# A change to a kernel

A Trainium2 kernel in raw Bass. Each change is traced through the code before it is run; then its result is given, and at the end why.

## The inputs

From the reference program:

~~~python
kernel_name = 'mk_sandwich_d1_jaxref_r8_4fcaf9'
~~~

The reference program's inputs, by name, type and shape:

~~~text
L0_attn_x: float32 [32, 256, 128]
L0_attn_in_proj_w: float32 [128, 512]
L0_attn_conv_w: float32 [256, 1, 3]
L0_attn_conv_b: float32 [256]
L0_attn_x_proj_w: float32 [256, 288]
L0_attn_dt_proj_w: float32 [256, 256]
L0_attn_dt_proj_b: float32 [256]
L0_attn_out_proj_w: float32 [256, 128]
L0_attn_A_log: float32 [256, 16]
L0_attn_D_param: float32 [256]
L0_ffn_gate_w: float32 [16, 128]
L0_ffn_Wg: float32 [16, 256, 128]
L0_ffn_Wu: float32 [16, 256, 128]
L0_ffn_Wd: float32 [16, 128, 256]
L0_ffn_Ws_g: float32 [256, 128]
L0_ffn_Ws_u: float32 [256, 128]
L0_ffn_Ws_d: float32 [128, 256]
~~~

## The kernel

This version passes the check below. Parts that the changes do not touch are left out, as marked.

~~~python
from contextlib import ExitStack
import numpy as np
import concourse.bass as bass
from concourse import mybir
F32 = mybir.dt.float32
BF16 = mybir.dt.bfloat16
ALU = mybir.AluOpType
ACT = mybir.ActivationFunctionType
AX = mybir.AxisListType
P = 128
# ... lines 11 to 16 stand in the diff
    TILES = TOK // P
    DI = a["w_z"].shape[1]
    H2 = DI // P
    NG = DI // 64
    NSP = 8
    PAIRS = B // 2
    N = 2 * S
    CH = N // P
    STEPS = H2 * 4
    ITEMS = 2 * STEPS
# ... lines 27 to 33 stand in the diff
        def sem(name, ctx=top):
            return ctx.enter_context(nc.semaphore(name))
        X = sb("X", [P, TILES, DM])
        ident = sb("ident", [P, P])
        stats = sb("stats", [P, TILES, 6])
        mv = sb("mv", [P, TILES, 2])
        lnv = sb("lnv", [P, TILES])
        rstd = sb("rstd", [P, TILES])
# ... lines 42 to 56 stand in the diff
            return ctx.enter_context(nc.sbuf_tensor(name, shape, dt))
        def sem(name):
            return ctx.enter_context(nc.semaphore(name))
        w_z = sb("w_z", [P, DI])
# ... lines 61 to 85 stand in the diff
        w_xdT = dup[:, 1, 1, 0, 0, :].rearrange("p (k n) -> p k n", k=2)
        w_dt = dup[:, 1, 1, 0, 1, :].rearrange("p (k n) -> p k n", k=2)
# ... lines 88 to 95 stand in the diff
        SMALL = 16 * len(small)
        x_in = [sem(f"x_in{i}") for i in range(4)]
        w_loaded = sem("w_loaded")
        conv_loaded = sem("conv_loaded")
        id_zero = sem("id_zero")
        id_ready = sem("id_ready")
# ... lines 102 to 104 left out
        decay_ready = sem("decay_ready")
        wc_ready = sem("wc_ready")
        skip_ready = sem("skip_ready")
        wp_ready = sem("wp_ready")
        wd_ready = sem("wd_ready")
        stats_ready = sem("stats_ready")
        mv_ready = sem("mv_ready")
        ln_ready = sem("ln_ready")
        rstd_ready = sem("rstd_ready")
# ... lines 114 to 125 stand in the diff
        mp_free = sem("mp_free")
# ... lines 127 to 143 stand in the diff
        BEFORE = (CONV0, CONV1, DELTA0, DELTA1, BC, Z0, Z1)
        before = BEFORE.index
        def place(n, stage):
            if is_at(n, 0):
                return 9 + stage - (stage > OUT)
            if is_at(n, PAIRS - 1):
                return 8 * n + 6
            return 8 * n + 8 + stage
        def over_pairs(eng, body):
            body(0, 0, 0, True, False)
            with eng.Fori(0, (PAIRS - 4) // 2) as j:
                body(2 * j + 1, 1, j, False, False)
                body(2 * j + 2, 0, j + 1, False, False)
            for n in range(PAIRS - 3, PAIRS):
# ... lines 158 to 167 stand in the diff
                if not (isinstance(no, int) and no == 0):
                    pe.wait_ge(mp_free, no)
                u = uz[:, 1 - par, 2:4, :]
                if stage in (CONV0, CONV1):
                    h = stage - CONV0
                    for tap in range(3):
                        last = nc.tensor.matmul(mp[:].rearrange("p (b t) -> p b t", b=2),
                                                w_conv[:, tap, h * P:(h + 1) * P],
                                                xhT[:, bass.ds(2 * m, 2), tap:tap + S], start=(tap == 0), stop=(tap == 2))
                elif stage in (Z0, Z1):
                    h = stage - Z0
                    last = nc.tensor.matmul(mp[:].rearrange("p (b t) -> p b t", b=2),
                                            w_z[:, h * P:(h + 1) * P],
                                            xhT[:, bass.ds(2 * m, 2), 1:S + 1], start=True, stop=True)
                elif stage in (DELTA0, DELTA1):
                    h = stage - DELTA0
                    pe.wait_ge(silu_done, m + 1)
                    for c in range(2):
                        last = nc.tensor.matmul(mp[:], w_delta[:, c, h * P:(h + 1) * P], u[:, c, :],
# ... lines 187 to 193 stand in the diff
                pe.wait_ge(gate_done, 2 * m + 2)
                for c in range(CH):
                    for h in range(H2):
                        last = nc.tensor.matmul(mp[:, c * DM:(c + 1) * DM], uz[:, par, h, c * P:(c + 1) * P],
                                                w_out[:, h, :], start=(h == 0), stop=(h == 1))
                last.then_inc(mp_ready, 1)
# ... lines 200 to 214 stand in the diff
                    if n >= 4:
                        pe.wait_ge(tp_free, n - 3)
                    for c in range(CH):
                        last = nc.tensor.transpose(tp[:, n % 4, c * P:(c + 1) * P], xh[:, n % 4, c, :], ident[:])
                    last.then_inc(tp_ready, 1)
            pe.wait_ge(id_ready, 1)
# ... lines 221 to 224 left out
            pe.wait_ge(tp_free, 1)
            project(CONV0, 0, 0, before(CONV0))
            project(CONV1, 0, 0, before(CONV1))
            for c in range(2):
                for r in range(2):
                    last = nc.tensor.matmul(wp[:, c, 0:DI], w_xdT[:, r, c * P:(c + 1) * P], w_dt[:, r, :],
                                            start=(r == 0), stop=(r == 1))
            last.then_inc(wp_ready, 1)
            pe.wait_ge(wd_ready, 1)
# ... lines 234 to 239 stand in the diff
            project(Z1, 0, 0, before(Z1))
            turn(3)
# ... lines 242 to 259 stand in the diff
                        sums(n, par, s - 1)
                    no = place(n, s)
                    if s == OUT:
                        if not first:
                            output(n - 1, 1 - par, no)
                    elif s in (CONV0, CONV1):
                        if not is_at(n, PAIRS - 2, PAIRS - 1):
                            project(s, n + 2, par, no)
                    elif not last:
# ... lines 269 to 296 stand in the diff
                    h = stage - CONV0
                    last = nc.scalar.activation(uz[:, 1 - par, 2 + h, :], mp[:], ACT.Identity, bias=conv_b[:, h:h + 1])
                elif stage in (Z0, Z1):
# ... lines 300 to 335 stand in the diff
                act.wait_ge(ln_ready, part + 1)
                nc.scalar.activation(rstd[:, t0:t1], lnv[:, t0:t1], ACT.Exp, scale=-0.5).then_inc(rstd_ready, 1)
            def turned(q):
                for n in range(QP * q, QP * q + QP):
                    act.wait_ge(tp_ready, n + 1)
                    nc.scalar.activation(xhT[:, 2 * n:2 * n + 2, 1:S + 1], tp[:, n % 4, :].rearrange("p (b t) -> p b t", b=2),
                                         ACT.Copy).then_inc(tp_free, 1)
            for tile, name in small:
                act.dma_start(tile, a[name]).then_inc(w_loaded, 16)
            act.dma_start(conv_rows, a["conv_w"].unsqueeze(0).broadcast_to([P, 3, DI])).then_inc(conv_loaded, 16)
            act.wait_ge(eps_ready, 1)
            inverse(0, 0, QT)
            act.wait_ge(decay_ready, 1)
            nc.scalar.activation(decay[:], decay[:], ACT.Exp).then_inc(exp_ready, 1)
# ... lines 350 to 353 left out
            act.wait_ge(mp_free, 2)
            nc.scalar.activation(uz[:, 1, 2:4, :], uz[:, 1, 2:4, :], ACT.Silu).then_inc(silu_done, 1)
            act.wait_ge(wp_ready, 1)
            nc.scalar.activation(w_delta[:], wp[:, :, 0:DI], ACT.Copy).then_inc(wd_ready, 1)
            nc.scalar.preload_act_table_set(LOG_EXP)
# ... lines 359 to 383 stand in the diff
                            act.wait_ge(mp_free, 8 * n + 6)
                            nc.scalar.activation(uz[:, par, 0:2, :], uz[:, par, 0:2, :], ACT.Silu).then_inc(silu_done, 1)
                        else:
                            evacuate(CONV1, n + 1, 1 - par, 8 if first else 8 * n + 7)
                            act.wait_ge(mp_free, 9 if first else 8 * n + 8)
                            nc.scalar.activation(uz[:, par, :, :], uz[:, par, :, :], ACT.Silu).then_inc(silu_done, 1)
                        nc.scalar.preload_act_table_set(LOG_EXP)
                    elif s == OUT + 1:
                        if not first:
                            evacuate(OUT, n - 1, 1 - par, no)
                    elif s == CONV0 + 1:
                        if not is_at(n, PAIRS - 2, PAIRS - 1):
                            evacuate(CONV0, n + 2, par, no)
# ... lines 397 to 440 stand in the diff
                    if i in (0, 8):
                        pool.wait_ge(dup_in[par][h], 64 * uses + 64)
                    if i == 0:
                        pool.wait_ge(b_in[par], 32 * uses + 32)
                    if i % 2 == 0 and not (first and i < RING):
                        pool.wait_ge(sum_done, STEPS * n + (i - RING) // 2 + 1)
# ... lines 447 to 473 stand in the diff
                    dve.wait_ge(silu_done, n + 2)
                nc.vector.tensor_tensor(uz[:, par, h, :], yp[:], uz[:, par, h, :], ALU.mult).then_inc(gate_done, 1)
            def statistics(t0, t1):
                for t in range(t0, t1):
                    nc.vector.bn_stats(stats[:, t, :], X[:, t, :]).then_inc(stats_ready, 1)
                for t in range(t0, t1):
                    dve.wait_ge(stats_ready, t + 1)
                    nc.vector.bn_aggr(mv[:, t, :], stats[:, t, :]).then_inc(mv_ready, 1)
            def norm(q):
                for n in range(QP * q, QP * q + QP):
                    if n >= 4:
                        dve.wait_ge(tp_ready, n - 3)
                    for c in range(CH):
                        t = CH * n + c
                        nc.vector.tensor_scalar(xh[:, n % 4, c, :], X[:, t, :], mv[:, t, 0:1], rstd[:, t:t + 1],
                                                ALU.subtract, ALU.mult).then_inc(xh_ready, 1)
            nc.vector.memset(eps[:], EPS).then_inc(eps_ready, 1)
# ... lines 491 to 503 stand in the diff
            dve.wait_ge(exp_ready, 1)
            nc.vector.tensor_scalar(decay[:], decay[:], -1.0, None, ALU.mult).then_inc(decay_ready, 1)
            for i in range(1, 4):
                dve.wait_ge(x_in[i], 16)
# ... lines 508 to 576 stand in the diff
                spread(2 * j + 2, 0, j + 1)
                spread(2 * j + 3, 1, j + 1)
# ... lines 579 to 585 stand in the diff
    FH = F // P
    PAIRS, N, CH = B // 2, 2 * S, 2 * S // P
    GB = P // E
    GROUPS = B // GB
    SLOTS = E * CAP
    EG = SLOTS // P
    Y = O
    with ExitStack() as ctx:
        def sb(name, shape, dt=F32, c=ctx):
            return c.enter_context(nc.sbuf_tensor(name, shape, dt))
        def ps(name, shape, c):
            return c.enter_context(nc.psum_tensor(name, shape, F32))
        def sems(c, *names):
            return [c.enter_context(nc.semaphore(n)) for n in names]
# ... lines 600 to 616 left out
        with ExitStack() as c:
# ... lines 618 to 630 left out
            tp, lp, yp = ps("tp3", [P, N], c), ps("lp3", [P, N], c), ps("yp3", [P, N], c)
# ... lines 632 to 644 left out
            soft, exp_done, sc_ready, turned_s, found, taken, spread, expanded, w_expanded, sl_ready, sl_out = sems(
# ... lines 646 to 649 left out
            so_ready, mo_ready, lo_ready, ro_ready, on_ready = sems(c, "so_ready", "mo_ready", "lo_ready", "ro_ready", "on_ready")
            sx_ready, mx_ready, lx_ready, rx_ready, x_ready = sems(c, "sx_ready", "mx_ready", "lx_ready", "rx_ready", "x_ready")
# ... lines 652 to 662 left out
            def _(sp):
                for tile, name in ((gate_wT, "gate_wT"), (wsgT, "wsgT"), (wsuT, "wsuT"), (wsdT, "wsdT")):
                    sp.dma_start(tile[:], a[name]).then_inc(wf_loaded, 16)
            @block.gpsimd
            def _(pool):
                nc.gpsimd.memset(mask_e[:], 0.0).then_inc(ones_set, 1)
                nc.gpsimd.memset(mask_b[:], 1.0).then_inc(ones_set, 1)
                nc.gpsimd.iota(i_t[:], pattern=[[1, S]], base=0, channel_multiplier=0).then_inc(iota_ready, 1)
                nc.gpsimd.iota(i_p[:], pattern=[[P, 2]], base=0, channel_multiplier=1).then_inc(iota_ready, 1)
                pool.wait_ge(ones_set, 2)
                nc.gpsimd.affine_select(out=mask_b[:], in_=mask_b[:], compare_op=ALU.is_ge, fill=0.0, base=0,
                                        pattern=[[-E, GB]], channel_multiplier=1).then_inc(masks_ready, 1)
                pool.wait_ge(masks_ready, 1)
                nc.gpsimd.affine_select(out=mask_b[:], in_=mask_b[:], compare_op=ALU.is_ge, fill=0.0, base=E - 1,
                                        pattern=[[E, GB]], channel_multiplier=-1).then_inc(masks_ready, 1)
                for n in range(GB):
                    if n:
# ... lines 680 to 689 stand in the diff
                                            best[:, g].unsqueeze(1).broadcast_to([P, E, CAP]), ALU.mult).then_inc(w_expanded, 1)
            @block.scalar
            def _(act):
                def inverse(g, mvt, r, l, ready, l_ready, r_ready):
                    act.wait_ge(ready, 2 * g + 2)
                    nc.scalar.activation(lno[:, l, bass.ds(g * GT, GT)], mvt[:, bass.ds(g * GT, GT), 1], ACT.Ln,
                                         scale=1.0 / P, bias=eps[:, 0:1]).then_inc(l_ready, 1)
                    act.wait_ge(l_ready, g + 1)
                    nc.scalar.activation(r[:, bass.ds(g * GT, GT)], lno[:, l, bass.ds(g * GT, GT)], ACT.Exp,
                                         scale=-0.5).then_inc(r_ready, 1)
# ... lines 700 to 938 left out
        XG = sb("XG", [P, E, B, CAP])
# ... lines 940 to 957 left out
def is_at(n, *values):
    return isinstance(n, int) and n in values
def gather(nc, XG, normed, idx_x, pick_b, col_t, load_weights, k):
    E, B, CAP = XG.shape[1:]
    SLOTS, GB, DM = E * CAP, pick_b.shape[1], k["DM"]
    with ExitStack() as c:
        def sb(name, shape, dt=F32):
            return c.enter_context(nc.sbuf_tensor(name, shape, dt))
# ... lines 966 to 970 left out
        xp = c.enter_context(nc.psum_tensor("xp", [P, 2, SLOTS], F32))
# ... lines 972 to 1022 left out
            def middle(n, par):
                act.wait_ge(rest_ready, n + 1)
                if not is_at(n, 0, 1):
                    act.wait_ge(xp_ready, n - 1)
                nc.scalar.activation(x_lo[:, par:par + 1, 0], xt[:, bass.ds(n, 1)], ACT.Copy).then_inc(mid_ready, 1)
# ... lines 1028 to 1066 left out
            def low(n, par):
                pool.wait_ge(mid_ready, n + 1)
                nc.gpsimd.tensor_tensor(x_lo[:, par:par + 1, 1], xt[:, bass.ds(n, 1)], x_lo[:, par:par + 1, 0], ALU.subtract
                                        ).then_inc(low_ready, 1)
# ... lines 1071 to 1082 left out
def run_experts(nc, XG, XO, first_out, weights, w_in, load_weights):
    E, B, CAP = XG.shape[1:]
    wg, wu, wd = weights
    FH = wd.shape[2]
    CB = B // 2
    M = CB * CAP
    DM = wd.shape[3]
    BT = P // CAP
    EP = P // CAP
    with ExitStack() as c:
        def sb(name, shape):
            return c.enter_context(nc.sbuf_tensor(name, shape, F32))
# ... lines 1095 to 1097 left out
        dp = c.enter_context(nc.psum_tensor("dpx", [P, 2, M], F32))
# ... lines 1099 to 1182 left out
def scatter(nc, X, Y, made, row_t, slot_i, slot_w, eps, out_v, k):
    S, DM, TILES = k["S"], k["DM"], k["TILES"]
    B, EG = k["B"], len(made)
# ... lines 1186 to 1188 left out
    DE = EG // 2
    AE = EG - DE
    slot_ib, slot_wb = (v[:].rearrange("p e g b -> p e (g b)") for v in (slot_i, slot_w))
    with ExitStack() as c:
        def sb(name, shape):
            return c.enter_context(nc.sbuf_tensor(name, shape, F32))
# ... lines 1195 to 1198 left out
        mean, lnv, rstd, shift = [sb(n, [P, TILES]) for n in ("mean5", "lnv5", "rstd5", "shift5")]
        yp = c.enter_context(nc.psum_tensor("yss", [P, 2, 512], F32))
# ... lines 1201 to 1248 left out
        def _(dve):
            def places(n, par):
                if not is_at(n, 0, 1):
                    dve.wait_ge(yp_ready, n - 1)
                for e in range(DE):
                    ins = nc.vector.tensor_scalar(put[:, par, e, :], row_t[:], slot_ib[:, e, bass.ds(n, 1)],
# ... lines 1255 to 1287 left out
            def add(g):
# ... lines 1289 to 1325 left out
def lay_out(inputs):
    i = {n.removeprefix("L0_"): np.asarray(v) for n, v in inputs.items()}
    DI, E, F, D = i["attn_out_proj_w"].shape[0], *i["ffn_Wg"].shape
    def rows(w):
        return np.ascontiguousarray(w.reshape(-1, P, w.shape[1]).transpose(1, 0, 2))
    wx = i["attn_x_proj_w"]
    bc = np.concatenate([wx[:, DI + 16:DI + 32], wx[:, DI:DI + 16]], 1)
    return {
        "x": np.ascontiguousarray(i["attn_x"]),
        "w_u": np.ascontiguousarray(i["attn_in_proj_w"][:, 0:DI]),
        "w_z": np.ascontiguousarray(i["attn_in_proj_w"][:, DI:]),
        "conv_w": np.ascontiguousarray(i["attn_conv_w"][:, 0, :].T),
# ... lines 1338 to 1344 stand in the diff
        "dskip": np.ascontiguousarray(i["attn_D_param"].reshape(-1, P).T),
        "gate_wT": np.ascontiguousarray(i["ffn_gate_w"].T),
        "wgT": np.ascontiguousarray(i["ffn_Wg"].transpose(2, 0, 1)),
        "wuT": np.ascontiguousarray(i["ffn_Wu"].transpose(2, 0, 1)),
        "wdT": np.ascontiguousarray(i["ffn_Wd"].reshape(E, D, F // P, P).transpose(3, 0, 2, 1)),
# ... lines 1350 to 1353 left out
~~~

## The check

Each version is built for the chip and then run in the instruction-level simulator with its race detector on. The run must end, and the outputs must be finite and agree with the reference within bounds. A version can fail by a data race, a semaphore race, a deadlock, NaN or inf, wrong values, a read of memory that it has not written, or a refusal by the build. The simulator fills memory that was never written with NaN and refuses most reads of bytes that still belong to an earlier tile. The race detector takes semaphore waits and drains, with what follows from them, as order. Queue order serves between TensorE's matmuls and transposes, except in the row-tile case below; on another engine it does not order a compute instruction's write after an earlier compute instruction's read, whatever the distance. It also counts as data races, when nothing orders them, two engines on one PSUM bank and 32-partition quadrant, reads included; two matmuls from different row tiles of one tiling mode into one bank and quadrant; and two Pool instructions in which different Q7 cores both read or both write the same 16 partitions, the cores being counted from each operand's start partition. A wait on an engine's compute instruction covers its earlier compute instructions. Most reads of SBUF or PSUM bytes last written under another tensor's name are refused, padding included.

## Change 1, to the kernel above

~~~diff
--- before.py
+++ after.py
@@ -11,6 +11,7 @@
 EPS = 1e-5
 LOG = "natural_log"
 LOG_EXP = "natural_log_exp_and_others"
+FAR = 3e38
 def build(nc, a, out):
     B, S, DM = a["x"].shape
     TOK = B * S
@@ -27,7 +28,7 @@
     SPI = 2
     x_v = a["x"].rearrange("b (c p) d -> p (b c) d", p=P)
     out_v = out.rearrange("b (c p) d -> p (b c) d", p=P)
-    b_rows = nc.dram_tensor("b_rows", (2, 16, N), F32, kind="Internal").ap()
+    bc_rows = nc.dram_tensor("bc_rows", (2, 32, N), F32, kind="Internal").ap()
     with ExitStack() as top:
         def sb(name, shape, dt=F32, ctx=top):
             return ctx.enter_context(nc.sbuf_tensor(name, shape, dt))
@@ -42,15 +43,17 @@
         eps = sb("eps", [P, 1])
         xhT = sb("xhT", [P, B, S + 2])
         O = xhT[:, :, 0:S].rearrange("p b (c d) -> p b c d", d=DM)
-        mamba(nc, a, X, xhT, O, ident, stats, mv, lnv, rstd, eps, x_v, b_rows,
+        x_back = [sem(f"x_back{i}") for i in range(2)]
+        mamba(nc, a, X, xhT, O, ident, stats, mv, lnv, rstd, eps, x_v, bc_rows, x_back,
               dict(B=B, S=S, DM=DM, TILES=TILES, DI=DI, H2=H2, NG=NG, NSP=NSP, PAIRS=PAIRS, N=N,
                    CH=CH, STEPS=STEPS, ITEMS=ITEMS, SPI=SPI))
-        experts(nc, a, X, O, xhT, ident, eps, out_v, dict(B=B, S=S, DM=DM, TILES=TILES))
-def mamba(nc, a, X, xhT, O, ident, stats, mv, lnv, rstd, eps, x_v, b_rows, k):
+        experts(nc, a, X, O, xhT, ident, eps, out_v, x_back, dict(B=B, S=S, DM=DM, TILES=TILES))
+def mamba(nc, a, X, xhT, O, ident, stats, mv, lnv, rstd, eps, x_v, bc_rows, x_back, k):
     B, S, DM, TILES, DI, H2, NG = (k[n] for n in ("B", "S", "DM", "TILES", "DI", "H2", "NG"))
     NSP, PAIRS, N, CH, STEPS, ITEMS, SPI = (
         k[n] for n in ("NSP", "PAIRS", "N", "CH", "STEPS", "ITEMS", "SPI"))
     RING = 8
+    LAG = 4
     SP1 = S + 2
     with ExitStack() as ctx:
         def sb(name, shape, dt=F32):
@@ -61,25 +64,25 @@
         w_conv = sb("w_conv", [P, 3, DI])
         conv_b = sb("conv_b", [P, H2])
         w_delta = sb("w_delta", [P, 2, DI])
-        w_bc = sb("w_bc", [P, 2, P])
+        w_bc = sb("w_bc", [P, 2, 32])
         dt_b = sb("dt_b", [P, H2])
         w_out = sb("w_out", [P, 2, DM])
         decay = sb("decay", [P, NG * NSP])
         dskip = sb("dskip", [P, H2])
+        neg_ident = sb("neg_ident", [P, P])
         skip_diag = sb("skip_diag", [P, H2, P])
         fold = sb("fold", [P, 64])
-        pick = sb("pick", [P, NSP, P], BF16)
         uz = sb("uz", [P, 2, 4, N])
         dd = sb("dd", [P, 2, H2, N])
-        relux, absx = dd[:, 0], dd[:, 1]
-        onep = sb("onep", [P, H2, N])
+        delta, absx = dd[:, 0], dd[:, 1]
+        relux = sb("relux", [P, H2, N])
+        logx = sb("logx", [P, H2, N])
         dup = sb("dup", [P, 2, 2, H2, 2, N])
-        bcf = sb("bcf", [P, N])
-        c3 = sb("c3", [P, 2, N], BF16)
+        bcf = sb("bcf", [32, N])
         b_dup = sb("b_dup", [P, 2, NSP, N])
+        c_dup = X[:].rearrange("p (k t) d -> p k (t d)", k=2).rearrange("p k (s n) -> p k s n", s=NSP)
         states = sb("states", [P, RING, SPI, N])
-        da = ctx.enter_context(nc.psum_tensor("da", [P, 2, SPI, N], F32))
-        cb = ctx.enter_context(nc.psum_tensor("cb", [P, SPI, N], F32))
+        da = ctx.enter_context(nc.psum_tensor("da", [P, 3, SPI, N], F32))
         yp = ctx.enter_context(nc.psum_tensor("yp", [P, N], F32))
         mp = ctx.enter_context(nc.psum_tensor("mp", [P, N], F32))
         xh = dup[:, 1, 0].rearrange("p h g (c d) -> p (h g) c d", d=DM)
@@ -88,8 +91,8 @@
         w_rest = dup[:, 1, 1, 1].rearrange("p g n -> p (g n)")
         w_u = w_rest[:, 0:DI]
         conv_rows = w_rest[:, DI:4 * DI].rearrange("p (k n) -> p k n", k=3)
-        tp = da[:].rearrange("p k s n -> p (k s) n")
-        wp = cb
+        tp = da[:, 0:2].rearrange("p k s n -> p (k s) n")
+        wp = da[:, 2]
         QT, QP = TILES // 4, PAIRS // 4
         small = [(w_u, "w_u"), (w_z[:], "w_z"), (conv_b[:], "conv_b"), (w_xdT, "w_xdT"), (w_dt, "w_dt"),
                  (w_bc[:], "w_bc"), (dt_b[:], "dt_b"), (w_out[:], "w_out"), (decay[:], "a_log"), (dskip[:], "dskip")]
@@ -114,12 +117,11 @@
         xh_ready = sem("xh_ready")
         tp_ready = sem("tp_ready")
         tp_free = sem("tp_free")
-        da_zeroed = sem("da_zeroed")
         da_ready = sem("da_ready")
         dbu_ready = sem("dbu_ready")
         scan_done = sem("scan_done")
-        hc_ready = sem("hc_ready")
-        cb_ready = sem("cb_ready")
+        hc_dve = sem("hc_dve")
+        hc_pool = sem("hc_pool")
         sum_done = sem("sum_done")
         gate_done = sem("gate_done")
         mp_ready = sem("mp_ready")
@@ -127,17 +129,15 @@
         silu_done = sem("silu_done")
         sp_exp = sem("sp_exp")
         sp_one = sem("sp_one")
-        sp_ready = sem("sp_ready")
+        sp_log = sem("sp_log")
         sp_lost = sem("sp_lost")
-        sp_fixed = sem("sp_fixed")
+        sp_sum = sem("sp_sum")
+        far_set = sem("far_set")
         delta_ready = sem("delta_ready")
-        du_ready = [sem(f"du_ready{h}") for h in range(H2)]
-        c_hi = sem("c_hi")
-        c_rest = sem("c_rest")
-        c_mid = sem("c_mid")
-        c3_ready = sem("c3_ready")
+        du_ready = sem("du_ready")
         rows_out = [sem(f"rows_out{i}") for i in range(2)]
         b_in = [sem(f"b_in{i}") for i in range(2)]
+        c_in = [sem(f"c_in{i}") for i in range(2)]
         dup_in = [[sem(f"dup_in{i}{h}") for h in range(H2)] for i in range(2)]
         block = ctx.enter_context(nc.Block())
         DELTA0, DELTA1, OUT, BC, Z0, Z1, CONV0, CONV1 = range(8)
@@ -158,10 +158,30 @@
                 body(n, n % 2, n // 2, False, n == PAIRS - 1)
         def item(i):
             return i // 8, SPI * (i % 8 // 2), i % 2
-        def factors_of(i, par):
-            return onep if i == 2 else da[:, (i - (i > 2) + par) % 2]
+        ON_POOL = (1, 4, 7, 10, 13)
+        POOL_C = len(ON_POOL)
+        DVE_C = ITEMS - POOL_C
+        BUFFER = (0, 1, 2, 0, 1, 2, 0, 2, 0, 2, 0, 1, 2, 0, 1, 2)
+        SOFT, SOFT_FIRST, BEFORE_SOFT, AFTER_SOFT = 1, 2, 4, 11
+        def on_pool(i):
+            return i in ON_POOL
+        def pool_c(n, i):
+            return POOL_C * n + sum(j <= i for j in ON_POOL)
+        def dve_c(n, i):
+            return DVE_C * n + i + 1 - sum(j <= i for j in ON_POOL)
+        def user_before(i):
+            j = i - 1
+            while BUFFER[j % ITEMS] != BUFFER[i]:
+                j -= 1
+            return j
+        def soft(m):
+            return da[:, SOFT_FIRST if is_at(m, 0) else SOFT]
         def first_columns(v):
-            return v.rearrange("p k (b t) -> p (k b) t", b=2)[:, :, 0:1]
+            return v.rearrange("p h (b t) -> p (h b) t", b=2)[:, :, 0:1]
+        def later_columns(v):
+            return v.rearrange("p h (b t) -> p (h b) t", b=2)[:, :, 1:S]
+        def rows_count(m):
+            return before(BC) + 1 if is_at(m, 0) else 8 * m + 4
         @block.tensor
         def _(pe):
             def project(stage, m, par, no):
@@ -187,7 +207,7 @@
                                                 start=(c == 0), stop=(c == 1))
                 elif stage == BC:
                     for c in range(2):
-                        last = nc.tensor.matmul(mp[:], w_bc[:, c, :], u[:, c, :], start=(c == 0), stop=(c == 1))
+                        last = nc.tensor.matmul(mp[0:32, :], w_bc[:, c, :], u[:, c, :], start=(c == 0), stop=(c == 1))
                 last.then_inc(mp_ready, 1)
             def output(m, par, no):
                 pe.wait_ge(mp_free, no)
@@ -200,15 +220,26 @@
             def sums(m, par, step):
                 h, q = step // 4, step % 4
                 if q == 0:
-                    if not (isinstance(m, int) and m == 0 and h == 0):
+                    if not (is_at(m, 0) and h == 0):
                         pe.wait_ge(gate_done, 2 * m + h)
                     nc.tensor.matmul(yp[:], skip_diag[:, h, :], uz[:, 1 - par, 2 + h, :], start=True, stop=False,
                                      skip_group_check=True)
+                pe.wait_ge(hc_dve, dve_c(m, 2 * step + 1))
+                if on_pool(2 * step + 1):
+                    pe.wait_ge(hc_pool, pool_c(m, 2 * step + 1))
                 for s in range(SPI):
                     for i in range(2):
                         last = nc.tensor.matmul(yp[64 * i:64 * i + 64, :], fold[:], states[:, (2 * step + i) % RING, s, :],
                                                 start=False, stop=(q == 3 and s == SPI - 1), skip_group_check=True)
                 last.then_inc(sum_done, 1)
+            def softplus(m):
+                pe.wait_ge(sp_lost, m + 1)
+                for h in range(H2):
+                    nc.tensor.matmul(soft(m)[:, h, :], neg_ident[:], logx[:, h, :], start=False, stop=False,
+                                     skip_group_check=True)
+                    last = nc.tensor.matmul(soft(m)[:, h, :], neg_ident[:], relux[:, h, :], start=False, stop=True,
+                                            skip_group_check=True)
+                last.then_inc(sp_sum, 1)
             def turn(q):
                 for n in range(QP * q, QP * q + QP):
                     pe.wait_ge(xh_ready, CH * (n + 1))
@@ -234,6 +265,8 @@
             project(DELTA0, 0, 0, before(DELTA0))
             project(DELTA1, 0, 0, before(DELTA1))
             project(BC, 0, 0, before(BC))
+            pe.wait_ge(skip_ready, H2 + 2)
+            softplus(0)
             turn(1)
             project(Z0, 0, 0, before(Z0))
             turn(2)
@@ -242,18 +275,8 @@
             for no, stage in enumerate((CONV0, CONV1)):
                 project(stage, 1, 1, len(BEFORE) + no)
             pe.wait_ge(tp_free, PAIRS)
-            pe.wait_ge(id_ready, 4)
-            pe.wait_ge(skip_ready, H2 + 1)
             def body(n, par, uses, first, last):
                 for s in range(STEPS):
-                    if not (first and s == 0):
-                        pe.wait_ge(hc_ready, ITEMS * n + 2 * s)
-                    if s == 0:
-                        pe.wait_ge(c3_ready, n + 1)
-                    for i in range(SPI):
-                        mm = nc.tensor.matmul(cb[:, i, :], pick[:, SPI * (s % 4) + i, :], c3[:, par, :],
-                                              start=True, stop=True)
-                    mm.then_inc(cb_ready, 1)
                     if s == 0 and not first:
                         sums(n - 1, 1 - par, STEPS - 1)
                     if s in (1, 2):
@@ -269,28 +292,34 @@
                         project(s, n + 1, 1 - par, no)
                     if s > 2:
                         sums(n, par, s - 1)
+                    if s == 3 and not last:
+                        softplus(n + 1)
             over_pairs(pe, body)
-            pe.wait_ge(hc_ready, ITEMS * PAIRS)
             sums(PAIRS - 1, (PAIRS - 1) % 2, STEPS - 1)
             output(PAIRS - 1, (PAIRS - 1) % 2, 8 * (PAIRS - 1) + 7)
         @block.scalar
         def _(act):
-            def decays(n, par, uses, first, i):
+            def free(n, i):
+                if on_pool(i):
+                    act.wait_ge(scan_done, ITEMS * n + i + 1)
+                else:
+                    act.wait_ge(hc_dve, dve_c(n, i))
+            def decays(n, par, uses, first, last, i):
                 h, s0, g = item(i)
-                factors = factors_of(i, par)
+                factors = da[:, BUFFER[i]]
                 if i in (0, 8):
                     act.wait_ge(dup_in[par][i // 8], 64 * uses + 64)
-                if i == 2:
-                    act.wait_ge(delta_ready, H2 * (n + 1))
-                elif not (first and i < 2):
-                    act.wait_ge(scan_done, ITEMS * n + i - 1 - (i in (3, 4)))
-                src = dup[:, par, 0, h, g, :].rearrange("p (b t) -> p b t", b=2)
+                j = user_before(i)
+                if not (first and j < 0):
+                    m, j = (n, j) if j >= 0 else (n - 1, j + ITEMS)
+                    if i == AFTER_SOFT and not last:
+                        act.wait_ge(du_ready, n + 2)
+                    else:
+                        free(m, j)
                 for s in range(SPI):
                     col = (2 * h + g) * NSP + s0 + s
-                    last = nc.scalar.activation(
-                        factors[:, s, :].rearrange("p (b t) -> p b t", b=2)[:, :, 1:S], src[:, :, 1:S],
-                        ACT.Exp, scale=decay[:, col:col + 1])
-                last.then_inc(da_ready, 1)
+                    ins = nc.scalar.activation(factors[:, s, :], dup[:, par, 0, h, g, :], ACT.Exp, scale=decay[:, col:col + 1])
+                ins.then_inc(da_ready, 1)
             def evacuate(stage, m, par, no):
                 act.wait_ge(mp_ready, no + 1)
                 if stage in (CONV0, CONV1):
@@ -300,36 +329,30 @@
                     last = nc.scalar.activation(uz[:, par, stage - Z0, :], mp[:], ACT.Copy)
                 elif stage in (DELTA0, DELTA1):
                     h = stage - DELTA0
-                    if stage == DELTA0 and not is_at(m, 0):
-                        act.wait_ge(delta_ready, H2 * m)
                     nc.scalar.activation(absx[:, h, :], mp[:], ACT.Abs, bias=dt_b[:, h:h + 1])
                     last = nc.scalar.activation(relux[:, h, :], mp[:], ACT.Relu, bias=dt_b[:, h:h + 1])
                 elif stage == OUT:
                     last = nc.scalar.activation(O[:, bass.ds(2 * m, 2)], mp[:].rearrange("p (b c d) -> p b c d", b=2, d=DM),
                                                 ACT.Copy)
                 last.then_inc(mp_free, 1)
-            def softplus(m, no):
+            def negative_exp(m, no):
                 act.wait_ge(mp_free, no + 1)
                 nc.scalar.activation(absx, absx, ACT.Exp, scale=-1.0).then_inc(sp_exp, 1)
+            def log(m):
+                if not is_at(m, 0):
+                    free(m - 1, BEFORE_SOFT)
                 act.wait_ge(sp_exp, m + 1)
-                nc.scalar.activation(onep[:], absx, ACT.Identity, bias=1.0).then_inc(sp_one, 1)
-            def log(m):
-                act.wait_ge(sp_lost, m + 1)
-                nc.scalar.activation(onep[:], onep[:], ACT.Ln).then_inc(sp_ready, 1)
+                nc.scalar.activation(soft(m), absx, ACT.Identity, bias=1.0).then_inc(sp_one, 1)
+                act.wait_ge(sp_one, m + 1)
+                nc.scalar.activation(logx[:], soft(m), ACT.Ln).then_inc(sp_log, 1)
+            def softplus(m):
+                act.wait_ge(sp_sum, m + 1)
+                nc.scalar.activation(later_columns(delta), later_columns(soft(m)), ACT.Copy, scale=-1.0).then_inc(delta_ready, 1)
             def parts(m, par, uses, no):
                 act.wait_ge(mp_ready, no + 1)
-                if not (isinstance(m, int) and m == 0):
-                    act.wait_ge(c3_ready, m)
+                if not is_at(m, 0):
                     act.wait_ge(rows_out[1 - par], 16 * (uses + par))
-                    if not (isinstance(m, int) and m == 1):
-                        act.wait_ge(cb_ready, STEPS * (m - 1))
-                nc.scalar.activation(bcf[:], mp[:], ACT.Copy)
-                nc.scalar.activation(c3[:, par, :], mp[:], ACT.Copy).then_inc(c_hi, 1)
-                act.wait_ge(c_hi, m + 1)
-                act.sem_inc(mp_free, 1)
-            def middle(m, par):
-                act.wait_ge(c_rest, m + 1)
-                nc.scalar.activation(c3[64:P, par, :], bcf[64:P, :], ACT.Copy).then_inc(c_mid, 1)
+                nc.scalar.activation(bcf[:], mp[0:32, :], ACT.Copy).then_inc(mp_free, 1)
             def inverse(part, t0, t1):
                 act.wait_ge(mv_ready, t1)
                 nc.scalar.activation(lnv[:, t0:t1], mv[:, t0:t1, 1], ACT.Ln, bias=eps[:, 0:1]).then_inc(ln_ready, 1)
@@ -359,25 +382,24 @@
             inverse(1, QT, TILES)
             evacuate(DELTA0, 0, 0, before(DELTA0))
             evacuate(DELTA1, 0, 0, before(DELTA1))
-            softplus(0, before(DELTA1))
+            negative_exp(0, before(DELTA1))
             log(0)
             parts(0, 0, 0, before(BC))
-            middle(0, 0)
+            softplus(0)
             turned(1)
             evacuate(Z0, 0, 0, before(Z0))
             turned(2)
             evacuate(Z1, 0, 0, before(Z1))
             turned(3)
             evacuate(CONV0, 1, 1, len(BEFORE))
-            act.wait_ge(da_zeroed, 1)
             act.wait_ge(decay_ready, 2)
             def body(n, par, uses, first, last):
                 nxt = uses + par if not isinstance(n, int) else (n + 1) // 2
-                if not first:
-                    nc.scalar.preload_act_table_set(LOG_EXP)
                 for s in range(STEPS):
-                    for i in ((0, 2, 1), (3,))[s] if s < 2 else (2 * s, 2 * s + 1):
-                        decays(n, par, uses, first, i)
+                    for i in (2 * s, 2 * s + 1):
+                        decays(n, par, uses, first, last, i)
+                        if i == 6 and not last:
+                            log(n + 1)
                     no = place(n, s - 1)
                     if s == 0:
                         if last:
@@ -397,44 +419,33 @@
                     elif last:
                         pass
                     elif s == BC + 1:
-                        log(n + 1)
+                        softplus(n + 1)
                         parts(n + 1, 1 - par, nxt, no)
                     else:
                         if s == DELTA0 + 1:
                             act.wait_ge(dup_in[par][1], 64 * uses + 64)
                         evacuate(s - 1, n + 1, 1 - par, no)
                         if s == DELTA1 + 1:
-                            softplus(n + 1, no)
-                        if s == Z0 + 1:
-                            middle(n + 1, 1 - par)
+                            negative_exp(n + 1, no)
             over_pairs(act, body)
             evacuate(OUT, PAIRS - 1, (PAIRS - 1) % 2, 8 * (PAIRS - 1) + 7)
             act.wait_ge(mp_free, 8 * (PAIRS - 1) + 8)
         @block.gpsimd
         def _(pool):
-            def delta(m, par):
-                pool.wait_ge(sp_ready, m + 1)
-                pool.wait_ge(sp_fixed, m + 1)
-                pool.wait_ge(silu_done, m + 1)
-                for h in range(H2):
-                    nc.gpsimd.tensor_tensor(dd[:, 0, h], dd[:, 0, h], onep[:, h], ALU.add).then_inc(delta_ready, 1)
-                    pool.wait_ge(delta_ready, H2 * m + h + 1)
-                    nc.gpsimd.tensor_tensor(dd[:, 1, h], dd[:, 0, h], uz[:, 1 - par, 2 + h, :], ALU.mult).then_inc(du_ready[h], 1)
+            def times_c(n, par, uses, i):
+                s0 = item(i)[1]
+                if i == ON_POOL[0]:
+                    pool.wait_ge(c_in[par], 32 * uses + 32)
+                pool.wait_ge(scan_done, ITEMS * n + i + 1)
+                nc.gpsimd.tensor_tensor(states[:, i % RING], states[:, i % RING], c_dup[:, par, s0:s0 + SPI, :], ALU.mult
+                                        ).then_inc(hc_pool, 1)
             nc.gpsimd.memset(ident[:], 0.0).then_inc(id_zero, 1)
-            nc.gpsimd.memset(pick[:], 0.0).then_inc(id_zero, 1)
-            pool.wait_ge(id_zero, 2)
+            pool.wait_ge(id_zero, 1)
             nc.gpsimd.affine_select(out=ident[:], in_=ident[:], compare_op=ALU.not_equal, fill=1.0,
                                     base=0, pattern=[[-1, P]], channel_multiplier=1).then_inc(id_ready, 1)
             nc.gpsimd.memset(xhT[:, :, 0:1], 0.0).then_inc(pads_ready, 1)
             nc.gpsimd.memset(xhT[:, :, SP1 - 1:SP1], 0.0).then_inc(pads_ready, 1)
-            v = pick[:].rearrange("p s (h j) -> p s h j", h=2)
-            for n, off in enumerate((0, 64, 96)):
-                if n:
-                    pool.wait_ge(id_ready, n + 1)
-                nc.gpsimd.affine_select(out=v, in_=v, compare_op=ALU.not_equal, fill=1.0, base=-off,
-                                        pattern=[[-1, NSP], [-NSP, 2], [0, 64]],
-                                        channel_multiplier=1).then_inc(id_ready, 1)
-            delta(0, 0)
+            nc.gpsimd.memset(first_columns(delta), FAR).then_inc(far_set, 1)
             def body(n, par, uses, first, last):
                 for i in range(ITEMS):
                     h, s0, g = item(i)
@@ -447,27 +458,29 @@
                     nc.gpsimd.tensor_tensor(states[:, i % RING], b_dup[:, par, s0:s0 + SPI, :],
                                             dup[:, par, 1, h, g, :].unsqueeze(1).broadcast_to([P, SPI, N]),
                                             ALU.mult).then_inc(dbu_ready, 1)
-                    if i == 11 and not last:
-                        delta(n + 1, 1 - par)
+                    if on_pool((i - LAG) % ITEMS):
+                        if i >= LAG:
+                            times_c(n, par, uses, i - LAG)
+                        elif not first:
+                            times_c(n - 1, 1 - par, 0, i - LAG + ITEMS)
             over_pairs(pool, body)
+            for i in ON_POOL:
+                if i >= ITEMS - LAG:
+                    times_c(PAIRS - 1, (PAIRS - 1) % 2, 0, i)
         @block.vector
         def _(dve):
-            def softplus(m):
-                dve.wait_ge(sp_one, m + 1)
-                nc.vector.scalar_tensor_tensor(absx, onep[:], -1.0, absx, ALU.add, ALU.subtract).then_inc(sp_lost, 1)
-                dve.wait_ge(sp_lost, m + 1)
-                nc.vector.tensor_tensor(relux, relux, absx, ALU.subtract).then_inc(sp_fixed, 1)
-            def split(m, par):
-                dve.wait_ge(c_hi, m + 1)
-                nc.vector.tensor_tensor(bcf[64:P, :], bcf[64:P, :], c3[64:P, par, :], ALU.subtract).then_inc(c_rest, 1)
-            def low(m, par):
-                dve.wait_ge(c_mid, m + 1)
-                nc.vector.tensor_tensor(c3[96:P, par, :], bcf[96:P, :], c3[96:P, par, :], ALU.subtract).then_inc(c3_ready, 1)
-            def times_c(n, i):
+            def times_c(n, par, i):
+                s0 = item(i)[1]
                 dve.wait_ge(scan_done, ITEMS * n + i + 1)
-                if i % 2 == 0:
-                    dve.wait_ge(cb_ready, STEPS * n + i // 2 + 1)
-                nc.vector.tensor_tensor(states[:, i % RING], states[:, i % RING], cb[:], ALU.mult).then_inc(hc_ready, 1)
+                nc.vector.tensor_tensor(states[:, i % RING], da[:, BUFFER[i]], c_dup[:, par, s0:s0 + SPI, :], ALU.mult
+                                        ).then_inc(hc_dve, 1)
+            def lost(m):
+                dve.wait_ge(sp_log, m + 1)
+                nc.vector.scalar_tensor_tensor(soft(m), soft(m), -1.0, absx, ALU.add, ALU.subtract).then_inc(sp_lost, 1)
+            def inputs(m, par):
+                dve.wait_ge(sp_sum, m + 1)
+                nc.vector.scalar_tensor_tensor(dd[:, 1], soft(m), -1.0, uz[:, 1 - par, 2:4, :], ALU.mult, ALU.mult
+                                               ).then_inc(du_ready, 1)
             def gate(n, par, h):
                 dve.wait_ge(sum_done, STEPS * n + 4 * h + 4)
                 if h == 0:
@@ -491,13 +504,14 @@
             dve.wait_ge(x_in[0], 16)
             statistics(0, QT)
             dve.wait_ge(w_loaded, SMALL)
-            nc.vector.tensor_scalar(decay[:], decay[:], 60.0, None, ALU.min).then_inc(decay_ready, 1)
+            nc.vector.tensor_scalar(decay[:], decay[:], 60.0, -80.0, ALU.min, ALU.max).then_inc(decay_ready, 1)
             dve.wait_ge(conv_loaded, 16)
             nc.vector.tensor_tensor(w_conv[:], conv_rows, w_u.unsqueeze(1).broadcast_to([P, 3, DI]), ALU.mult
                                     ).then_inc(wc_ready, 1)
             dve.wait_ge(id_ready, 1)
             for h in range(H2):
                 nc.vector.tensor_scalar(skip_diag[:, h, :], ident[:], dskip[:, h:h + 1], None, ALU.mult).then_inc(skip_ready, 1)
+            nc.vector.tensor_scalar(neg_ident[:], ident[:], -1.0, None, ALU.mult).then_inc(skip_ready, 1)
             nc.vector.tensor_tensor(fold[:], ident[:, 0:64], ident[:, 64:P], ALU.add).then_inc(skip_ready, 1)
             dve.wait_ge(rstd_ready, 1)
             norm(0)
@@ -508,69 +522,74 @@
                 statistics(i * QT, (i + 1) * QT)
             dve.wait_ge(rstd_ready, 2)
             norm(1)
-            softplus(0)
-            split(0, 0)
-            low(0, 0)
+            lost(0)
+            inputs(0, 0)
             norm(2)
             norm(3)
-            dve.wait_ge(tp_free, PAIRS)
-            nc.vector.memset(first_columns(da[:].rearrange("p k s n -> p (k s) n")), 0.0).then_inc(da_zeroed, 1)
-            dve.wait_ge(da_zeroed, 1)
             def body(n, par, uses, first, last):
                 for i in range(ITEMS):
+                    ring, factors = states[:, i % RING], da[:, BUFFER[i]]
+                    dve.wait_ge(da_ready, ITEMS * n + i + 1)
+                    dve.wait_ge(dbu_ready, ITEMS * n + i + 1)
+                    to = ring if on_pool(i) else factors
+                    nc.vector.tensor_tensor_scan(to.rearrange("p s t -> p (s t)"), factors.rearrange("p s t -> p (s t)"),
+                                                 ring.rearrange("p s t -> p (s t)"),
+                                                 0.0, ALU.mult, ALU.add).then_inc(scan_done, 1)
+                    if i == 0 and not first:
+                        times_c(n - 1, 1 - par, ITEMS - 1)
                     if i == 1:
-                        dve.wait_ge(delta_ready, H2 * (n + 1))
-                        nc.vector.memset(first_columns(onep[:]), 0.0).then_inc(da_zeroed, 1)
-                    if i == 2:
-                        dve.wait_ge(da_zeroed, n + 2)
-                    dve.wait_ge(da_ready, ITEMS * n + i + 1 + (i == 1))
-                    dve.wait_ge(dbu_ready, ITEMS * n + i + 1)
-                    nc.vector.tensor_tensor_scan(states[:, i % RING].rearrange("p s t -> p (s t)"),
-                                                 factors_of(i, par)[:].rearrange("p s t -> p (s t)"),
-                                                 states[:, i % RING].rearrange("p s t -> p (s t)"),
-                                                 0.0, ALU.mult, ALU.add).then_inc(scan_done, 1)
-                    if i:
-                        times_c(n, i - 1)
-                    elif not first:
-                        times_c(n - 1, ITEMS - 1)
-                    if i == 2 and not first:
+                        dve.wait_ge(c_in[par], 32 * uses + 32)
+                    if i and not on_pool(i - 1):
+                        times_c(n, par, i - 1)
+                    if i == 3 and not first:
                         gate(n - 1, 1 - par, 1)
-                    if i == 10:
+                    if i == 6 and not last:
+                        lost(n + 1)
+                    if i == 9 and not last:
+                        inputs(n + 1, 1 - par)
+                    if i == 11:
                         gate(n, par, 0)
-                    if i == 5 and not last:
-                        softplus(n + 1)
-                    if i == 10 and not last:
-                        split(n + 1, 1 - par)
-                    if i == 12 and not last:
-                        low(n + 1, 1 - par)
             over_pairs(dve, body)
-            times_c(PAIRS - 1, ITEMS - 1)
+            times_c(PAIRS - 1, (PAIRS - 1) % 2, ITEMS - 1)
             gate(PAIRS - 1, (PAIRS - 1) % 2, 1)
             dve.wait_ge(gate_done, 2 * PAIRS)
         @block.sync
         def _(sp):
             def spread(m, par, uses):
-                sp.wait_ge(c_hi, m + 1)
-                if not (isinstance(m, int) and m < 2):
-                    sp.wait_ge(b_in[par], 32 * uses)
-                    sp.wait_ge(dbu_ready, ITEMS * (m - 1))
-                    sp.wait_ge(da_ready, ITEMS * (m - 1))
-                sp.dma_start(b_rows[par], bcf[16:32, :]).then_inc(rows_out[par], 16)
-                sp.wait_ge(rows_out[par], 16 * uses + 16)
-                for sh in range(2):
-                    sp.dma_start(b_dup[64 * sh:64 * sh + 64, par],
-                                 b_rows[par, NSP * sh:NSP * sh + NSP, :].unsqueeze(0).broadcast_to([64, NSP, N])
-                                 ).then_inc(b_in[par], 16)
-                for h in range(H2):
-                    sp.wait_ge(du_ready[h], m + 1)
+                rows = bc_rows[par].rearrange("(k s) n -> k s n", k=4)
+                def broadcast(dst, first, arrived):
+                    for sh in range(2):
+                        sp.dma_start(dst[64 * sh:64 * sh + 64], rows[first + sh].unsqueeze(0).broadcast_to([64, NSP, N])
+                                     ).then_inc(arrived, 16)
+                def channels(h):
                     for g in range(2):
                         for sh in range(2):
                             sp.dma_start(dup[64 * sh:64 * sh + 64, par, :, h, g, :],
                                          dd[64 * g:64 * g + 64, :, h]).then_inc(dup_in[par][h], 16)
+                if not is_at(m, 0, 1):
+                    sp.wait_ge(b_in[par], 32 * uses)
+                    sp.wait_ge(c_in[par], 32 * uses)
+                    sp.wait_ge(dbu_ready, ITEMS * m - ITEMS)
+                    sp.wait_ge(da_ready, ITEMS * m - ITEMS)
+                sp.wait_ge(mp_free, rows_count(m))
+                sp.dma_start(bc_rows[par], bcf[:]).then_inc(rows_out[par], 16)
+                sp.wait_ge(rows_out[par], 16 * uses + 16)
+                broadcast(b_dup[:, par], 2, b_in[par])
+                sp.wait_ge(delta_ready, m + 1)
+                sp.wait_ge(du_ready, m + 1)
+                channels(0)
+                if is_at(m, 0, 1):
+                    sp.wait_ge(xh_ready, TILES // 2 * (m + 1))
+                else:
+                    sp.wait_ge(hc_pool, POOL_C * (m - 1))
+                    sp.wait_ge(hc_dve, DVE_C * m - DVE_C)
+                broadcast(c_dup[:, par], 0, c_in[par])
+                channels(1)
             for i in range(4):
                 if i == 1:
                     sp.wait_ge(w_loaded, SMALL)
                 sp.dma_start(X[:, i * QT:(i + 1) * QT, :], x_v[:, i * QT:(i + 1) * QT, :]).then_inc(x_in[i], 16)
+            sp.wait_ge(far_set, 1)
             spread(0, 0, 0)
             spread(1, 1, 0)
             with sp.Fori(0, (PAIRS - 2) // 2) as j:
@@ -579,7 +598,13 @@
             for i in range(2):
                 sp.wait_ge(rows_out[i], 16 * PAIRS // 2)
                 sp.wait_ge(b_in[i], 32 * PAIRS // 2)
-def experts(nc, a, X, O, xhT, ident, eps, out_v, k):
+                sp.wait_ge(c_in[i], 32 * PAIRS // 2)
+            for i in range(2):
+                half = slice(i * TILES // 2, (i + 1) * TILES // 2)
+                sp.wait_ge(hc_dve, DVE_C * (PAIRS - 1 + i))
+                sp.wait_ge(hc_pool, POOL_C * (PAIRS - 1 + i))
+                sp.dma_start(X[:, half, :], x_v[:, half, :]).then_inc(x_back[i], 16)
+def experts(nc, a, X, O, xhT, ident, eps, out_v, x_back, k):
     B, S, DM, TILES = (k[n] for n in ("B", "S", "DM", "TILES"))
     E, F = a["wgT"].shape[1:]
     CAP = int(S * 2.0 / E)
@@ -680,10 +705,12 @@
                         pool.wait_ge(masks_ready, n + 2)
                     nc.gpsimd.affine_select(out=mask_e[:], in_=mask_e[:], compare_op=ALU.not_equal, fill=1.0,
                                             base=-E * n, pattern=[[-1, E]], channel_multiplier=1).then_inc(masks_ready, 1)
-                with pool.Fori(0, PAIRS) as n:
-                    pool.wait_ge(on_ready, CH * n + CH)
-                    gx = X[:, bass.ds(CH * n, CH), :].rearrange("p (b c) d -> p b c d", c=2)
-                    nc.gpsimd.tensor_tensor(gx, gx, O[:, bass.ds(2 * n, 2)], ALU.add).then_inc(x_ready, 1)
+                for half in range(2):
+                    pool.wait_ge(x_back[half], 16)
+                    with pool.Fori(half * PAIRS // 2, (half + 1) * PAIRS // 2) as n:
+                        pool.wait_ge(on_ready, CH * n + CH)
+                        gx = X[:, bass.ds(CH * n, CH), :].rearrange("p (b c) d -> p b c d", c=2)
+                        nc.gpsimd.tensor_tensor(gx, gx, O[:, bass.ds(2 * n, 2)], ALU.add).then_inc(x_ready, 1)
                 for g in range(GROUPS):
                     pool.wait_ge(found, GROUPS * (CAP // 8 - 1) + g + 1)
                     nc.gpsimd.tensor_tensor(w_x[:, g].rearrange("p (e c) -> p e c", e=E), me,
@@ -1338,7 +1365,7 @@
         "conv_b": np.ascontiguousarray(i["attn_conv_b"].reshape(-1, P).T),
         "w_xdT": rows(wx[:, 0:DI].T),
         "w_dt": rows(i["attn_dt_proj_w"]),
-        "w_bc": rows(np.concatenate([bc] * 4, 1)),
+        "w_bc": rows(bc),
         "dt_b": np.ascontiguousarray(i["attn_dt_proj_b"].reshape(-1, P).T),
         "w_out": rows(i["attn_out_proj_w"]),
         "a_log": np.ascontiguousarray(i["attn_A_log"].reshape(DI // 64, 64, 2, 8).transpose(2, 1, 0, 3).reshape(P, -1)),
~~~

### Trace

1. Hunks in the diff's order.
 - `FAR` is added; `b_rows` becomes `bc_rows` (2,32,N); `x_back` semaphores are added.
 - `w_bc` shrinks to 32 columns; `pick`, `onep`, `c3` and `cb` go; `neg_ident`, `relux`, `logx` and the view `c_dup` of `X` come; `da` grows to three buffers.
 - `tp` is `da[:, 0:2]` and `wp` is `da[:, 2]`.
 - Semaphores: `hc_dve` and `hc_pool` replace `hc_ready`; `sp_log`, `sp_sum`, `far_set` and `c_in` are new; `du_ready` becomes a single semaphore.
 - Helpers: `ON_POOL`, `BUFFER`, `soft`, `user_before`.
 - PE: `sums` waits anew, `softplus` is new, the broadcast matmuls go. ACT: `decays`, `log`, `softplus` and `parts` change. Pool: `delta` goes, `times_c` comes. DVE: scan targets, `lost` and `inputs`. SP: `spread`, and the reload of `X`. Experts: `x_back` waits.

2. Sizes. The old PSUM tiles (`da` 2x2, `cb` 2, `yp`, `mp`) suggest N = 512, one bank per row of N. The new `da` takes 6 banks, plus `yp` and `mp`: 8 in all. SBUF per partition: removed are `pick` 2048, `onep` 4096, `c3` 2048 and 768 from `w_bc`; added are `neg_ident` 512, `relux` 4096 and `logx` 4096. The total shrinks by 256 bytes, so space is fine.

3. Operand legality. `tensor_tensor_scan` reads `factors` (PSUM) and `ring` (SBUF). `lost` reads `soft(m)` (PSUM) and `absx` (SBUF). `inputs` reads `soft(m)` and `uz`. `times_c` on DVE reads `da` and `c_dup`. Each has one PSUM tensor input, in fp32. The Pool `times_c` touches SBUF only. All are legal.

4. First columns. `memset(first_columns(delta), FAR)` is followed by `far_set`, and `sp.wait_ge(far_set, 1)` precedes every spread. ACT writes only `later_columns(delta)`. With decay held between -80 and 60 before its exp, the smallest product is about e^-80 * 3e38, roughly 5e3 and negated, so the exp gives 0 and the scan resets. No NaN arises there.

5. `c_dup` over `X`. For m = 0 the wait `xh_ready >= TILES // 2` covers `norm(0)` and `norm(1)`, the tiles of half 0; m = 1 waits for all tiles. Statistics precede these on DVE. The reload waits `DVE_C * (PAIRS - 1 + i)` and the matching `hc_pool`, and experts wait `x_back[half]`. The name stays `X`, so this aliasing is closed.

6. Are the seeds of the `start=False` matmuls in `softplus` kept? The PE accumulates where the written-bit is set. For `soft(0)` the `wp` matmuls set only columns 0 to DI-1 in each bank, so in the later columns the first matmul overwrites the seed. The seed is only the rounding remainder from `lost`, so the value moves by a rounding amount. This is no failure by itself.

7. `soft(0)` is `da[:, 2]`, earlier read by ACT as `wp`. Before ACT writes it, `act.wait_ge(sp_exp, m + 1)` waits on a later ACT instruction, which covers the `w_delta` read. Closed.

8. Who reads `soft(m)` after the PE sum, and are the readers ordered? ACT: `act.wait_ge(sp_sum, m + 1)`, then `activation(later_columns(delta), later_columns(soft(m)), ...)` incrementing `delta_ready`. DVE: `dve.wait_ge(sp_sum, m + 1)`, then `scalar_tensor_tensor(dd[:, 1], soft(m), ...)` incrementing `du_ready`.
 - m = 0: both wait for `sp_sum >= 1` and then read the two banks of `da[:, 2]` over all partitions. ACT goes from `parts(0)` into `softplus(0)`; DVE goes from `lost(0)` into `inputs(0)`.
 - `delta_ready` is awaited only by SP. `du_ready` is awaited by SP and by ACT at item 11, which comes after ACT's own `softplus`. Neither orders the two reads.
 - Middle trip: ACT runs `softplus(n + 1)` at s = 4 after decays 8 and 9; DVE runs `inputs(n + 1)` after scan 9, which needs `da_ready` for item 9. That increment comes before ACT's copy, so it leaves the pair open.
 The Trainium skill's PSUM page says ScalarE and VectorE on one bank and quadrant at once collide, reads against reads included. This is an unordered pair on every schedule.

9. Does `sums` wait for both of its ring slots? Step s reads items 2s and 2s+1. The waits are `hc_dve >= dve_c(m, 2s+1)` and, only `if on_pool(2 * step + 1)`, `hc_pool`. `ON_POOL` is (1, 4, 7, 10, 13).
 - Step 0: items 0, 1; item 1 is Pool and awaited. Step 3: item 7 awaited. Step 6: item 13 awaited.
 - Step 2: items 4 (Pool) and 5 (DVE). `on_pool(5)` is false, so no `hc_pool` wait. Step 5: item 10 with 11, likewise.

10. Could another wait cover item 4? For n = 0, `hc_dve >= dve_c(0, 5)` = 4 is raised by DVE's `times_c` for item 5, after scan 6, which needs `dbu_ready >= 7`. Pool runs `times_c` for item 4 at its iteration 8 (`LAG = 4`), after the ninth `dbu_ready` increment, so 7 does not cover it. PE's `mp_free` waits lead to ACT, whose `free` waits only on `scan_done` or `hc_dve`. Nothing before `sums(n, par, 2)` waits on `hc_pool` for item 4. The PE can read `states[:, 4]` while Pool rewrites it, or before: a second race, which may also put unmultiplied states into `yp`.

11. Is there a deadlock that comes first? PE `softplus(n+1)` at s = 3 needs `sp_lost`, raised by DVE at i = 6, which needs `sp_log` from ACT after decays 6; ACT's `log` needs `sp_exp` from s = 2 and the scan of item 4. Pool's iteration i waits for the sum of step (i-8)/2, whose Pool products were issued by iteration i-3. ACT's item 11 needs `inputs` at DVE i = 9. The chain moves forward.

12. Buffer reuse: `BUFFER` 1 serves items 1, 4, 11 and 14, leaving it to `soft` between. `log` waits for scan 4 and item 11 waits for `du_ready`. Closed.

13. Weighing. Two unordered pairs stand: the ACT and DVE reads of the same `soft(m)` banks, met already at m = 0 before the main loop, and the PE read of `states[:, 4]` and `states[:, 2]` against Pool's product in steps 2 and 5. Both are data races; the PSUM one should come first. The forecast is a failure by a data race.

Verdict before the run: it fails with a data race (chance of passing: 4 in 100).

### Result

The version failed with a data race.

~~~text
PsumBankConflict: PSUM bank conflict (core 0): Activation READ(da) and the earlier DVE READ(da) both use PSUM bank 4, partitions 0-31, and nothing orders them: the earlier instruction is DVE instruction #170 and engine Activation is only synchronized with DVE instructions through #169.
Prior Instruction I-2118 : DVE TensorScalarPtr wait:S[sp_sum]>=1 out=[dt.float32@dd_set+1024:[[2048, 128], [1, 1024]]] in=[dt.float32@da_set+2048:[[3072, 128], [1, 1024]], -1, dt.float32@uz_set+3072:[[4096, 128], [1, 1024]]] op0=AluOpType.mult reverse0=False op1=AluOpType.mult reverse1=False apply_transpose=False is_tensor_scalar_addr=False is_scalar_tensor_tensor=True is_tensor_tensor_scan=False negate_second_output=False  update:S[du_ready]++1
Current Instruction I-890 : ACT Activation wait:S[sp_sum]>=1 out=[dt.float32@dd_set+1:[[2048, 128], [256, 4], [1, 255]]] in=[dt.float32@da_set+2049:[[3072, 128], [256, 4], [1, 255]], 0, -1, 0] func=ActivationFunctionType.Copy  update:S[delta_ready]++1
  F
~~~

## Trying a fix

Step 8 found it: DVE #170 is `inputs(0)`, and the Activation copy is `softplus(0)` on bank 4; `inputs` should wait for `delta_ready`. Steps 9 and 10 need `hc_pool` for even items. The removed `da_zeroed` wait also ordered ACT's `tp` reads before item 0; `tp_free` restores that.

~~~diff
--- before.py
+++ after.py
@@ -226,5 +226,5 @@
                                      skip_group_check=True)
                 pe.wait_ge(hc_dve, dve_c(m, 2 * step + 1))
-                if on_pool(2 * step + 1):
+                if on_pool(2 * step) or on_pool(2 * step + 1):
                     pe.wait_ge(hc_pool, pool_c(m, 2 * step + 1))
                 for s in range(SPI):
@@ -393,4 +393,5 @@
             turned(3)
             evacuate(CONV0, 1, 1, len(BEFORE))
+            act.wait_ge(tp_free, PAIRS)
             act.wait_ge(decay_ready, 2)
             def body(n, par, uses, first, last):
@@ -479,5 +480,5 @@
                 nc.vector.scalar_tensor_tensor(soft(m), soft(m), -1.0, absx, ALU.add, ALU.subtract).then_inc(sp_lost, 1)
             def inputs(m, par):
-                dve.wait_ge(sp_sum, m + 1)
+                dve.wait_ge(delta_ready, m + 1)
                 nc.vector.scalar_tensor_tensor(dd[:, 1], soft(m), -1.0, uz[:, 1 - par, 2:4, :], ALU.mult, ALU.mult
                                                ).then_inc(du_ready, 1)
~~~

`delta_ready` follows ACT's read of `soft(m)`, so DVE reads later, and ACT's `du_ready` wait at item 11 then covers both reads. The counts match: one increment per pair, and `pool_c` counts items 4 and 10. No cycle appears: ACT copies after decays 9 without awaiting DVE's `inputs`, and Pool multiplies item 4 needing only step 0's sum. A hidden fault in left-out lines or in the written-bits remains the main risk; passing is likelier than not. Chance of passing: 82 in 100.

The patched version produced NaN or inf.

~~~text
NonfiniteError: dt.float32@dup_set:[[8192, 128], [1, 512]]_scaled_and_biased has 128 nonfinite elements, 0.1953125%
~~~

### A second try, on top of the first

The bank conflict no longer shows, so the first cause stands; a range fault it hid now appears. The message names `dup` at offset 0 after scaling, 128 of 128 x 512 elements: two first columns in 64 partitions. `decays` multiplies `FAR` = 3e38 by `decay`, which overflows fp32 once the magnitude exceeds about 1.13; likely half of the partitions do. Step 4 checked only the smallest product. The line at fault is `FAR = 3e38`, but the clamp admits e^-80 to e^60, and no one constant serves both ends: finiteness at e^60 needs `FAR` below 3e12, while a zero exp at e^-80 needs above 5e36. A repair needs both: `FAR` = 1e12 and a lower clamp of -20 give magnitudes from 2e3 to 1.2e38. Raising that clamp keeps the old upper bound.

~~~diff
--- before.py
+++ after.py
@@ -12,5 +12,5 @@
 LOG = "natural_log"
 LOG_EXP = "natural_log_exp_and_others"
-FAR = 3e38
+FAR = 1e12
 def build(nc, a, out):
     B, S, DM = a["x"].shape
@@ -506,5 +506,5 @@
             statistics(0, QT)
             dve.wait_ge(w_loaded, SMALL)
-            nc.vector.tensor_scalar(decay[:], decay[:], 60.0, -80.0, ALU.min, ALU.max).then_inc(decay_ready, 1)
+            nc.vector.tensor_scalar(decay[:], decay[:], 60.0, -20.0, ALU.min, ALU.max).then_inc(decay_ready, 1)
             dve.wait_ge(conv_loaded, 16)
             nc.vector.tensor_tensor(w_conv[:], conv_rows, w_u.unsqueeze(1).broadcast_to([P, 3, DI]), ALU.mult
~~~

Every boundary product is now finite, and its exp is 0, so both batches and both states still reset in the scan. A decay raised to e^-20 moves a factor by about 2e-9 times delta, below rounding for ordinary deltas. No wait or size changes. The last run stopped early, at a first decay activation, so a later race or a wrong value in the main loop could still appear, but the recount of buffers and counts found none. Chance of passing: 86 in 100.

The patched version passed the check.

The run confirms that the races and the overflow no longer show; the patched version was not run on a chip. The waits are cures, though `tp_free` was not tested alone; the finite products remove the overflow that the simulator refuses, and a chip would likely have given the same zeros without them. "needing only step 0's sum" is false: Pool's iteration 8 also awaits `dup_in`, and the product `scan_done`. "1.2e38" should be 1.1e38. Rates below e^-20 are given up. For finite products and a zero exp alone, "A repair needs both" is too strong: a smaller `FAR` still above 5e36 with an upper clamp of about 4 in place of 60.0 would have kept the -80.0, but it would have cut the large rates and so likely changed the values.

## Why change 1 failed

Two engines on one PSUM bank and quadrant conflict, reads included: the stated check and the skill's PSUM page both say so. A shared producer wait orders neither reader. Before the change the softplus terms lay in SBUF, in `onep` and `dd`, and Pool formed `delta`, so no such pair existed.

The second fault has another rule: the simulator refuses a nonfinite scaled input, even where its exp would be 0. Before the change the first columns were set to 0.0 by `memset` and were never scaled.

A chip is exposed to the first fault. The PSUM page reports that overlapping ScalarE and VectorE reads of one bank and quadrant raise `PSUM_COLLISION` and mostly return wrong data. For the second, the skill's ScalarE page gives exp of -Inf as 0, measured, so a chip would likely still reset the scan. This kernel was not run on one.

The trace in hindsight. The forecast of a data race was right, and step 8 decided it. Step 4 closes too early: it bounds the smallest product with `FAR` and leaves the large ones, whose overflow the next run reported. Step 12 does too: "item 11 waits for `du_ready`. Closed." In the failing version `du_ready` followed only the DVE read, so ACT's own read of `soft(n + 1)` at s = 4 was not ordered before its item 11 write; by the check's rule queue order does not order that. It was likely another race, and the new `inputs` wait removes it. No step noticed that removing the `da_zeroed` wait left ACT's last `tp` reads unordered before item 0. Neither of these, nor the gap of steps 9 and 10, was reported by a run of its own; the patched version closes all three. With its `inputs` wait, SP's own `delta_ready` wait is implied by `du_ready` and could go. Step 5's claim about experts rests partly on left-out readers of `X`.

To carry over. When a change lets ScalarE and VectorE read one PSUM bank and quadrant, the same bytes or not, after one shared semaphore, check that one engine's read is awaited by the other, since a common producer wait orders neither read. When it puts a large constant in place of a reset, check the largest product as well as the smallest.
